# A change to a kernel

A Trainium2 kernel in raw Bass. Each change is traced through the code before it is run; then its result is given, and at the end why.

## The inputs

The reference program's inputs, by name, type and shape:

~~~text
L0_attn_a_x: float32 [8, 256, 128]
L0_attn_a_Wq: float32 [128, 1024]
L0_attn_a_Wk: float32 [128, 1024]
L0_attn_a_Wv: float32 [128, 1024]
L0_attn_a_Wo: float32 [1024, 128]
L0_attn_a_bo: float32 [128]
L0_attn_b_W_in: float32 [772, 128]
L0_attn_b_conv_w: float32 [512, 4]
L0_attn_b_conv_b: float32 [512]
L0_attn_b_dt_bias: float32 [4]
L0_attn_b_A_log: float32 [4]
L0_attn_b_D: float32 [4]
L0_attn_b_norm_w: float32 [256]
L0_attn_b_W_out: float32 [128, 256]
L0_ffn_shared_w1: float32 [512, 128]
L0_ffn_shared_w2: float32 [128, 512]
L0_ffn_experts_w1: float32 [8, 512, 128]
L0_ffn_experts_w2: float32 [8, 128, 512]
L0_ffn_gate_w: float32 [8, 128]
~~~

## The kernel

This version passes the check below. Parts that the changes do not touch are left out, as marked.

~~~python
from contextlib import ExitStack
import numpy as np
import concourse.bass as bass
from concourse import mybir
from concourse.alu_op_type import AluOpType as ALU
F32 = mybir.dt.float32
BF16 = mybir.dt.bfloat16
I32 = mybir.dt.int32
U32 = mybir.dt.uint32
ACT = mybir.ActivationFunctionType
AX = mybir.AxisListType
P = 128
B, N, D = 8, 256, 128
T = B * N // P
TB = N // P
H, DH = 16, 64
PAIRS = H // 2
EPS = 1e-5
SCALE = DH ** -0.5
LARGE = 3.0e38
def phase_semaphore(nc, sems, name):
    sems.append(nc.alloc_semaphore(name))
    return sems[-1]
def end_phase(nc, sems):
# ... lines 25 to 54 stand in the diff
        def sem(name):
            return phase_semaphore(nc, sems, name)
        wq = sb("wq", [P, H * DH])
        wk = sb("wk", [P, H * DH])
        wv = sb("wv", [P, H * DH])
        wo = sb("wo", [P, PAIRS, D])
        bo = sb("bo", [P, D])
        ident = sb("ident", [P, P])
        rel_i = sb("rel_i", [P, QW], I32)
        rel = sb("rel", [P, QW])
        relm = sb("relm", [P, QW])
        bias = sb("bias", [P, H, QW])
        XB = sb("XB", [P, T, D])
        stats = sb("stats", [P, TB, 6])
        mv = sb("mv", [P, TB, 2])
        veps = sb("veps", [P, TB])
        half = sb("half", [P, TB])
        rstd = sb("rstd", [P, TB])
        xn = sb("xn", [P, TB, D])
        xT = sb("xT", [P, N])
        qT = sb("qT", [P, PAIRS, N])
        kT = sb("kT", [P, PAIRS, N])
        V = sb("V", [P, TB, H, DH + 1])
        S = sb("S", [P, 4, QW])
        low = sb("low", [P, 4, 2])
        E = sb("E", [P, 4, QW])
        ET = sb("ET", [P, 2, 2, QW])
        rden = sb("rden", [P, 2, 4])
        O = sb("O", [P, TB, H * DH])
        OT = sb("OT", [P, PAIRS, N])
# ... lines 85 to 97 stand in the diff
        bias_ok = sem("bias_ok")
        xb_ok = sem("xb_ok")
        mean_ok = sem("mean_ok")
        stat_ok = sem("stat_ok")
        var_ok = sem("var_ok")
        rstd_ok = sem("rstd_ok")
        xn_ok = sem("xn_ok")
        s_ok = sem("s_ok")
        low_ok = sem("low_ok")
        e_ok = sem("e_ok")
        et_ps = sem("et_ps")
        et_even = sem("et_even")
        et_odd = sem("et_odd")
# ... lines 111 to 140 stand in the diff
                sp.wait_ge(clear_ok, 1)
                for layer in range(LAYERS):
                    sp.dma_start(dram[f"slots{layer}"].rearrange("(t p) d -> p t d", p=P), clear[:, :, :])\
                      .then_inc(later_in, 16)
                sp.wait_ge(later_in, 16 * (len(w) + LAYERS))
            @block.gpsimd
            def _(pool):
                pool.dma_start(bo[:, :], dram["bo"].rearrange("(a d) -> a d", a=1).broadcast_to([P, D]))\
                    .then_inc(bo_in, 16)
                pool.memset(ident[:, :], 1.0).then_inc(consts, 1)
                pool.wait_ge(consts, 1)
# ... lines 152 to 154 left out
                pool.memset(V[:, :, :, DH:DH + 1], 1.0).then_inc(consts, 1)
                pool.iota(rel_i[:, 0:P], [[-1, P]], base=0, channel_multiplier=1).then_inc(consts, 1)
                pool.iota(rel_i[:, P:QW], [[-1, N]], base=P, channel_multiplier=1).then_inc(consts, 1)
                pool.wait_ge(consts, 6)
                pool.tensor_copy(rel[:, :], rel_i[:, :]).then_inc(consts, 1)
                pool.wait_ge(consts, 7)
                pool.affine_select(out=relm[:, 0:P], in_=rel[:, 0:P], compare_op=ALU.is_ge, fill=-1e33,
                                   base=0, pattern=[[-1, P]], channel_multiplier=1).then_inc(consts, 1)
                pool.affine_select(out=relm[:, P:QW], in_=rel[:, P:QW], compare_op=ALU.is_ge, fill=-1e33,
                                   base=P, pattern=[[-1, N]], channel_multiplier=1).then_inc(consts, 1)
                pool.wait_ge(consts, 9)
                root = np.float32((2.0 ** 8) ** (1.0 / H))
                slopes = (np.float32(1.0) / root ** np.arange(1, H + 1, dtype=np.float32)) / np.float32(SCALE)
# ... lines 168 to 179 stand in the diff
                pool.memset(clear[:, :, :], 0.0).then_inc(consts, 1)
# ... lines 181 to 194 stand in the diff
                        dve.bn_aggr(mv[:, t, :], stats[:, t, :]).then_inc(mean_ok, 1)
                    dve.wait_ge(mean_ok, b * 4 + 4)
# ... lines 197 to 219 stand in the diff
                            for h in (2 * p, 2 * p + 1):
                                dve.wait_ge(bias_ok, h + 1)
                                dve.wait_ge(s_ok, b * H + h + 1)
# ... lines 223 to 229 stand in the diff
                                        ALU.add, ALU.min, low[:, h % 4, q:q + 1])
                                last.then_inc(low_ok, 1)
                        elif step == "turn":
                            dve.wait_ge(et_ps, b * H + 2 * p + 2)
                            if p >= 2:
                                dve.wait_ge(o_ps, b * PAIRS + p - 1)
                            dve.tensor_copy(ET[:, p % 2, 1, :], turned[1][:, 0:QW]).then_inc(et_odd, 1)
                        elif step == "values":
                            dve.wait_ge(o_ps, b * PAIRS + p + 1)
                            ov = O_ps[:, 0:4 * (DH + 1)].rearrange("p (h t d) -> p t h d", h=2, t=TB)
                            dve.reciprocal(rden[:, p % 2, :].rearrange("p (t h) -> p t h", t=TB),
                                           ov[:, :, :, DH]).then_inc(rden_ok, 1)
                            dve.wait_ge(rden_ok, b * PAIRS + p + 1)
                            for t in range(TB):
                                last = dve.tensor_tensor(
                                    O[:, t, P * p:P * p + P].rearrange("p (h d) -> p h d", h=2),
                                    ov[:, t, :, 0:DH],
# ... lines 247 to 296 stand in the diff
                            for h in (2 * p, 2 * p + 1):
                                act.wait_ge(low_ok, b * H + h + 1)
                                if h >= 4:
                                    act.wait_ge(et_ps, b * H + h - 3)
                                for q, (c0, c1) in enumerate(((0, P), (P, QW))):
                                    last = act.activation(E[:, h % 4, c0:c1], S[:, h % 4, c0:c1], ACT.Exp,
                                                          bias=low[:, h % 4, q:q + 1], scale=-1.0)
                                last.then_inc(e_ok, 1)
                        elif step == "turn":
                            act.wait_ge(et_ps, b * H + 2 * p + 1)
                            if p >= 2:
                                act.wait_ge(o_ps, b * PAIRS + p - 1)
# ... lines 309 to 373 stand in the diff
                            pe.wait_ge(et_odd, b * PAIRS + p + 1)
                            for e in range(2):
                                h = 2 * p + e
                                for t in range(TB):
                                    c = (2 * e + t) * (DH + 1)
                                    for k in range(t + 1):
                                        last = pe.matmul(O_ps[:, c:c + DH + 1],
                                                         ET[:, p % 2, e, P * (t + k):P * (t + k) + P],
                                                         V[:, k, h, :], start=(k == 0), stop=(k == t))
# ... lines 383 to 405 stand in the diff
                                    last = pe.matmul(O_ps[:, D * t:D * t + D], OT[:, c, P * t:P * t + P],
# ... lines 407 to 421 stand in the diff
NSLOT = 2 * B * N // P + E_N - 1
LAYERS = 2
ROW = D + 2
RESULTS = 2 * T * P
def slot_steps(eng, step, end):
    for j in range(7):
        step(j, j)
    with eng.Fori(0, 7) as i:
        for u in range(7, 11):
            step(i * 4 + u, u)
    for j in range(35, end):
# ... lines 433 to 435 left out
def ffn_phase(nc, sems, dram, X, w, layer):
    GROUP = 4
    GROUPS = T // GROUP
    with ExitStack() as ctx:
        def sb(name, shape, dt=F32):
            return ctx.enter_context(nc.sbuf_tensor(f"f{layer}_{name}", shape, dt))
        def sem(name):
            return phase_semaphore(nc, sems, f"f{layer}_{name}")
        stats = sb("stats", [P, T, 6])
# ... lines 445 to 449 left out
        xT = sb("xT", [P, T * P])
# ... lines 451 to 479 left out
        after = sb("after", [1, NSLOT, E_N])
# ... lines 481 to 491 left out
        bank = [ctx.enter_context(nc.psum_tensor(f"f{layer}_bank{i}", [P, 512], F32)) for i in range(8)]
# ... lines 493 to 496 left out
        xn_ok = sem("xn_ok")
        copied = sem("copied")
        xT_ps = sem("xT_ps")
        xT_ok = sem("xT_ok")
# ... lines 501 to 521 left out
        y_ps = sem("y_ps")
# ... lines 523 to 527 left out
        slots, results = dram[f"slots{layer}"], dram[f"results{layer}"]
        J = NSLOT
        def add_results(eng, g, s, done):
            eng.wait_ge(so_ok, GROUPS)
            eng.wait_ge(back[g], 16)
            for k in range(2):
                eng.tensor_tensor(X[:, s, :], X[:, s, :], Y[:, s, k, :], ALU.add).then_inc(done, 1)
                eng.wait_ge(done, 2 * g + k + 1)
        with nc.Block() as block:
            @block.sync
            def _(sp):
                def load(j, n):
                    sp.dma_start(xg[:, n % 4, :], slots[bass.ds(j * P, P), :]).then_inc(xg_in[n % 4], 16)
                def step(j, n):
                    if n + 4 < J:
                        sp.wait_ge(tag_ok, j + 1)
                        load(j + 4, n)
                sp.wait_ge(sent, 16 * 2 * T)
                for j in range(4):
                    load(j, j)
                slot_steps(sp, step, J)
                for n in range(4):
                    sp.wait_ge(y_out[n], 16 * ((J + 3 - n) // 4))
                for g in range(GROUPS):
                    s = slice(GROUP * g, GROUP * g + GROUP)
                    sp.dma_start(Y[:, s, :, :], results[0:RESULTS, :].rearrange("(p t k) d -> p t k d", p=P, k=2)
                                 [:, s, :, :]).then_inc(back[g], 16)
            @block.gpsimd
            def _(pool):
# ... lines 557 to 561 left out
                def reciprocal_root(g):
                    pool.wait_ge(mean_ok, 2 * GROUP * (g + 1))
                    s = slice(GROUP * g, GROUP * g + GROUP)
                    pool.tensor_scalar(veps[:, s], mv[:, s, 1], EPS, None, ALU.add).then_inc(veps_ok, 1)
                    pool.wait_ge(veps_ok, g + 1)
                    pool.tensor_tensor(rstd[:, s], veps[:, s], half[:, s], ALU.pow).then_inc(rstd_ok, 1)
                for g in range(GROUPS):
                    reciprocal_root(g)
# ... lines 570 to 585 left out
                for t in range(T):
                    for k in range(2):
                        pool.indirect_dma_start(
                            slots, bass.IndirectOffsetOnAxis(ap=slot_i[:, k, t:t + 1].bitcast(U32), axis=0),
                            xn[:, k, t, :], None).then_inc(sent, 16)
                def step(j, n):
                    pool.wait_ge(y_ok, j + 1)
                    pool.sem_inc(passed, 1)
                    pool.indirect_dma_start(
                        results, bass.IndirectOffsetOnAxis(ap=to[:, n % 4:n % 4 + 1].bitcast(U32), axis=0),
                        yo[:, n % 4, :], None).then_inc(y_out[n % 4], 16)
                slot_steps(pool, step, J)
                for g in range(GROUPS):
                    add_results(pool, g, slice(GROUP * g, GROUP * g + 1), pool_x)
            @block.vector
            def _(dve):
# ... lines 602 to 609 left out
                def row_stats(g):
                    for t in range(GROUP * g, GROUP * g + GROUP):
                        dve.bn_stats(stats[:, t, :], X[:, t, :]).then_inc(mean_ok, 1)
                    dve.wait_ge(mean_ok, 2 * GROUP * g + GROUP)
                    for t in range(GROUP * g, GROUP * g + GROUP):
                        dve.bn_aggr(mv[:, t, :], stats[:, t, :]).then_inc(mean_ok, 1)
                def row_norm(g):
                    dve.wait_ge(rstd_ok, g + 1)
                    for t in range(GROUP * g, GROUP * g + GROUP):
                        last = dve.tensor_scalar(xn[:, 0, t, 0:D], X[:, t, :], mv[:, t, 0:1], rstd[:, t:t + 1],
                                                 ALU.subtract, ALU.mult)
                    last.then_inc(xn_ok, 1)
                row_stats(0)
                for g in range(1, GROUPS):
                    row_stats(g)
                    row_norm(g - 1)
                row_norm(GROUPS - 1)
# ... lines 627 to 630 left out
                for k, choice in enumerate((first, second)):
                    chain(dve.tensor_reduce(best[:, k, :], L[:, :, :], AX.X, ALU.max))
                    chain(dve.tensor_tensor(eq[:, :, :], L[:, :, :], over_experts(best[:, k, :]), ALU.is_equal))
                    chain(dve.tensor_tensor(rank[:, :, :], eq[:, :, :], pr, ALU.mult))
                    chain(dve.tensor_reduce(top[:, k, :], rank[:, :, :], AX.X, ALU.max))
# ... lines 636 to 674 left out
                def weights(j, n):
# ... lines 676 to 678 left out
                    dve.tensor_copy(up[:, n % 2, :], w["e1"][:, bass.ds(start, HID)]).then_inc(up_ok, 1)
# ... lines 680 to 699 left out
            def _(act):
                for g in range(GROUPS):
                    act.wait_ge(xT_ps, g + 1)
                    act.activation(xT[:, 512 * g:512 * g + 512], bank[g][:, :], ACT.Copy).then_inc(xT_ok, 1)
                    s = slice(GROUP * g, GROUP * g + GROUP)
                    act.activation(xn[:, 1, s, 0:D], xn[:, 0, s, 0:D], ACT.Copy).then_inc(copied, 1)
# ... lines 706 to 713 left out
                def step(j, n):
                    if n < J:
                        act.wait_ge(h_ps, j + 1)
                        if n >= 2:
                            act.wait_ge(y_ps, j - 1)
                        act.activation(hT[:, n % 2, :], bank[2 + n % 2][:, :], ACT.Silu).then_inc(h_ok, 1)
                    if n >= 1:
                        act.wait_ge(tag_ok, j)
                        act.wait_ge(y_ps, j)
# ... lines 723 to 726 left out
            def _(pe):
                def logits(g):
                    pe.wait_ge(xT_ok, g + 1)
# ... lines 730 to 751 left out
                for g in range(GROUPS):
                    pe.wait_ge(xn_ok, g + 1)
                    for t in range(GROUP):
                        last = pe.transpose(bank[g][:, P * t:P * t + P], xn[:, 0, GROUP * g + t, 0:D], ident[:, :])
                    last.then_inc(xT_ps, 1)
# ... lines 757 to 778 left out
                def step(j, n):
# ... lines 780 to 792 left out
                    if n >= 1:
# ... lines 794 to 801 left out
                        last.then_inc(y_ps, 1)
# ... lines 803 to 806 left out
NH = 4
HD = 64
CH = NH * HD
TAPS = 4
def mixer_phase(nc, sems, dram, X):
# ... lines 812 to 815 left out
    with ExitStack() as ctx:
        def sb(name, shape, dt=F32):
            return ctx.enter_context(nc.sbuf_tensor(f"m_{name}", shape, dt))
        def sem(name):
            return phase_semaphore(nc, sems, f"m_{name}")
        w_in = sb("w_in", [P, 3 * CH + NH])
# ... lines 822 to 828 left out
        stats = sb("stats", [P, T, 6])
# ... lines 830 to 834 left out
        xT = sb("xT", [P, T * P])
# ... lines 836 to 868 left out
        bank = [ctx.enter_context(nc.psum_tensor(f"m_bank{i}", [P, 512], F32)) for i in range(8)]
# ... lines 870 to 875 left out
        xn_ok = sem("xn_ok")
        xT_ps = sem("xT_ps")
        xT_ok = sem("xT_ok")
# ... lines 879 to 907 left out
        y_ps = sem("y_ps")
# ... lines 909 to 915 left out
        o_ps = sem("o_ps")
        x_ok = sem("x_ok")
        with nc.Block() as block:
            @block.sync
            def _(sp):
                for name, tile in (("w_in", w_in), ("conv_w", conv_w), ("conv_b", conv_b), ("norm_w", norm_w),
                                   ("w_out", w_out)):
                    sp.dma_start(tile[:], dram[name]).then_inc(w_ok, 16)
                for name, tile in (("dt_bias", dt_bias), ("a_log", a_log), ("d_skip", d_skip)):
                    sp.dma_start(tile[:, :], dram[name].broadcast_to([P, NH])).then_inc(p_in, 16)
                sp.wait_ge(rows_ok, 1)
                sp.dma_start(dram["cum_rows"], cum_rows[:, :]).then_inc(rows_out, 16)
                sp.wait_ge(rows_out, 16)
# ... lines 929 to 934 left out
            def _(pool):
# ... lines 936 to 950 left out
                def segments(g):
                    if not (isinstance(g, int) and g == 0):
                        pool.wait_ge(decay_ok, g * ROWS)
                        pool.wait_ge(y_ps, g)
# ... lines 955 to 971 left out
                def mean_square(g):
                    pool.wait_ge(msq_ok, g + 1)
                    pool.wait_ge(x_ok, g * GT + 1)
# ... lines 975 to 978 left out
                def turn(g, has_next):
# ... lines 980 to 987 left out
            def _(dve):
# ... lines 989 to 996 left out
                with dve.Fori(0, T) as t:
                    dve.bn_stats(stats[:, bass.ds(t, 1), :], X[:, bass.ds(t, 1), :]).then_inc(stat, 1)
                dve.wait_ge(stat, T)
                for t in range(T):
                    dve.bn_aggr(mv[:, t, :], stats[:, t, :]).then_inc(stat, 1)
                n = 2 * T
                dve.wait_ge(stat, n)
                dve.tensor_scalar(veps[:, :], mv[:, :, 1], EPS, None, ALU.add).then_inc(var_ok, 1)
                dve.wait_ge(rstd_ok, 1)
                with dve.Fori(0, T) as t:
                    dve.tensor_scalar(xn[:, bass.ds(t, 1), :], X[:, bass.ds(t, 1), :], mv[:, bass.ds(t, 1), 0],
                                      rstd[:, bass.ds(t, 1)], ALU.subtract, ALU.mult).then_inc(xn_ok, 1)
                for g in range(2):
                    dve.wait_ge(xT_ps, 2 * g + 2)
                    dve.tensor_copy(xT[:, 512 * (2 * g + 1):512 * (2 * g + 2)], bank[2 * g + 1][:, :])\
                       .then_inc(xT_ok, 1)
# ... lines 1013 to 1019 left out
                dve.tensor_scalar(onep[:, :, :], small[:, :, :], 1.0, None, ALU.add).then_inc(onep_ok, 1)
# ... lines 1021 to 1040 left out
                def convolve(g):
                    for c in range(4):
                        dve.wait_ge(tap_ok, (g * 4 + c) * 2 + 2)
                        for k in range(TAPS - 1):
                            a = acc[:, c, :].rearrange("p (r l) -> p r l", r=ROWS)
                            dve.scalar_tensor_tensor(out=a, in0=U[:, c, :, k:k + N], scalar=conv_w[:, c, k:k + 1],
                                                     in1=a, op0=ALU.mult, op1=ALU.add).then_inc(conv, 1)
# ... lines 1048 to 1052 left out
                dve.sem_inc(y1_ok, 1)
                dve.sem_inc(x_ok, 1)
                def turn(g, has_next):
# ... lines 1056 to 1081 left out
                    for q in range(ROWS):
                        dve.wait_ge(y_ps, g + 1)
# ... lines 1084 to 1091 left out
                    dve.tensor_scalar(msq[:, :], ssq[:, :], 1.0 / CH, EPS, ALU.mult, ALU.add).then_inc(msq_ok, 1)
                    dve.wait_ge(yr_ok, g + 1)
                    dve.wait_ge(o_ps, g + 1)
                    for t in range(GT):
                        Xt = X[:, bass.ds(g * GT + t, 1), :].rearrange("p a d -> p (a d)")
                        dve.scalar_tensor_tensor(out=Xt, in0=bank[6][:, D * t:D * t + D], scalar=yr[:, t:t + 1],
                                                 in1=Xt, op0=ALU.mult, op1=ALU.add).then_inc(x_ok, 1)
# ... lines 1099 to 1102 left out
            def _(act):
                for g in range(2):
                    act.wait_ge(xT_ps, 2 * g + 1)
                    act.activation(xT[:, 1024 * g:1024 * g + 512], bank[2 * g][:, :], ACT.Copy).then_inc(xT_ok, 1)
# ... lines 1107 to 1112 left out
                def taps(g):
                    for c in range(4):
                        act.wait_ge(xbc_ps, g * 4 + c + 1)
                        ps = bank[(0, 1, 2, 7)[c]][:, :]
                        act.activation(U[:, c, :, TAPS - 1:TAPS - 1 + N], ps.rearrange("p (r l) -> p r l", r=ROWS),
                                       ACT.Copy).then_inc(tap_ok, 1)
# ... lines 1119 to 1131 left out
                act.sem_inc(ssq_ok, 1)
                def turn(g, has_next):
# ... lines 1134 to 1136 left out
                    for q in range(ROWS):
                        act.wait_ge(x_ps, g * ROWS + q + 1)
                        act.wait_ge(xdt_ok, g * ROWS + q + 1)
                        act.activation(xs[:, q * TB:q * TB + TB, :], bank[q][:, :].rearrange("p (t c) -> p t c", t=TB),
                                       ACT.Copy).then_inc(xs_ok, 1)
# ... lines 1142 to 1145 left out
                    for t in range(GT):
                        act.wait_ge(yg_ok, g * ROWS + t // TB + 1)
# ... lines 1148 to 1157 left out
            def _(pe):
                pe.wait_ge(consts, 9)
                pe.wait_ge(xn_ok, T)
                for t in range(T):
                    last = pe.transpose(bank[t // 4][:, P * (t % 4):P * (t % 4) + P], xn[:, t, :], ident[:, :])
                    if t % 4 == 3:
                        last.then_inc(xT_ps, 1)
                pe.wait_ge(xT_ok, 4)
# ... lines 1166 to 1170 left out
                def project(g):
                    for c in range(4):
                        pe.matmul(bank[(0, 1, 2, 7)[c]][:, :], w_in[:, CH + P * c:CH + P * c + P],
                                  xT[:, bass.ds(g * ROWS * N, ROWS * N)], start=True, stop=True).then_inc(xbc_ps, 1)
# ... lines 1175 to 1188 left out
                def turn(g, has_next):
# ... lines 1190 to 1215 left out
                    last.then_inc(y_ps, 1)
# ... lines 1217 to 1222 left out
                    pe.wait_ge(x_ok, g * GT + 1)
# ... lines 1224 to 1227 left out
                    last.then_inc(o_ps, 1)
# ... lines 1229 to 1232 left out
def hybrid_kernel(nc, dram, out, phases="afmf"):
    dram = dict(dram)
    for layer in range(LAYERS):
        dram[f"slots{layer}"] = nc.dram_tensor(f"slots{layer}", [NSLOT * P, ROW], F32).ap()
        dram[f"results{layer}"] = nc.dram_tensor(f"results{layer}", [RESULTS + NSLOT * P, D], F32).ap()
    dram["cum_rows"] = nc.dram_tensor("cum_rows", [T * NH, P], F32).ap()
    with ExitStack() as ctx:
        X = ctx.enter_context(nc.sbuf_tensor("X", [P, T, D], F32))
# ... lines 1241 to 1244 left out
        for phase in phases:
            if phase == "a":
                attention_phase(nc, sems, dram, X, w)
            elif phase == "f":
                ffn_phase(nc, sems, dram, X, w, layer)
                layer += 1
            elif phase == "m":
                mixer_phase(nc, sems, dram, X)
            end_phase(nc, sems)
        with nc.Block() as block:
            @block.sync
            def _(sp):
                sp.dma_start(out.rearrange("(t p) d -> p t d", p=P), X[:, :, :]).then_inc(stored, 16)
                sp.wait_ge(stored, 16)
# ... lines 1259 to 1275 left out
def kernel(**inputs):
# ... lines 1277 to 1280 left out
    dram = {n[3:]: nc.dram_tensor(n, list(a.shape), F32, kind="ExternalInput").ap() for n, a in arrays.items()}
# ... lines 1282 to 1285 left out
~~~

## The check

Each version is built for the chip and then run in the instruction-level simulator with its race detector on. The run must end, and the outputs must be finite and agree with the reference within bounds. A version can fail by a data race, a semaphore race, a deadlock, NaN or inf, wrong values, a read of memory that it has not written, or a refusal by the build. The simulator fills memory that was never written with NaN and refuses most reads of bytes that still belong to an earlier tile. The race detector takes semaphore waits and drains, with what follows from them, as order. Queue order serves between TensorE's matmuls and transposes, except in the row-tile case below; on another engine it does not order a compute instruction's write after an earlier compute instruction's read, whatever the distance. It also counts as data races, when nothing orders them, two engines on one PSUM bank and 32-partition quadrant, reads included; two matmuls from different row tiles of one tiling mode into one bank and quadrant; and two Pool instructions in which different Q7 cores both read or both write the same 16 partitions, the cores being counted from each operand's start partition. A wait on an engine's compute instruction covers its earlier compute instructions. Most reads of SBUF or PSUM bytes last written under another tensor's name are refused, padding included.

## Change 1, to the kernel above

~~~diff
--- before.py
+++ after.py
@@ -25,30 +25,31 @@
     nc.clear_and_free_semaphores(sems)
     nc.all_engine_barrier()
     sems.clear()
-def attention_steps(has_next):
+def attention_steps(behind, jobs, ahead):
     s = []
     for p in range(PAIRS):
         s.append(("scores", p))
+        if jobs:
+            s.append(("q", p))
+        if p == 1 and behind:
+            s.append(("project", 0))
         if p >= 1:
             s.append(("turn", p - 1))
         s.append(("exps", p))
+        if jobs:
+            s.append(("k", p))
         if p >= 2:
             s.append(("values", p - 2))
         if p >= 3:
             s.append(("outT", p - 3))
-        if has_next and p == 3:
-            s.append(("stats", 0))
-        if has_next and p == 4:
-            s.append(("norm", 0))
-        if has_next and p == 5:
-            s.append(("xT", 0))
-    jobs = [("job", j) for j in range(20)] if has_next else []
-    s += jobs[0:3] + [("turn", 7), ("values", 6), ("outT", 5)]
-    s += jobs[3:8] + [("values", 7), ("outT", 6)] + jobs[8:16] + [("outT", 7)] + jobs[16:20]
-    return s + [("project", 0)]
+        if ahead and p in (3, 5):
+            s.append(("stats" if p == 3 else "norm", 0))
+    v = [[("v", i)] if jobs else [] for i in range(4)]
+    s += v[0] + [("turn", 7), ("values", 6)] + v[1] + [("outT", 5), ("values", 7)]
+    s += v[2] + [("outT", 6)] + v[3] + [("outT", 7)]
+    return s + ([("xT", 0)] if ahead else []) + ([("project", 1)] if not jobs else [])
 def attention_phase(nc, sems, dram, X, w):
     QW = 3 * P
-    JOBS = 20
     with ExitStack() as ctx:
         def sb(name, shape, dt=F32):
             return ctx.enter_context(nc.sbuf_tensor(name, shape, dt))
@@ -85,13 +86,15 @@
         bank = [ctx.enter_context(nc.psum_tensor(f"bank{i}", [P, 512], F32)) for i in range(8)]
         turned = [bank[4], bank[5]]
         O_ps, side = bank[6], bank[7]
-        job_bank = [bank[7], bank[0], bank[1]]
+        job = bank[3]
+        v_bank = [bank[1], bank[2], bank[3], bank[4]]
         clear = sb("clear", [P, NSLOT, ROW])
         clear_i = sb("clear_i", [P, NSLOT], I32)
         later_in = sem("later_in")
         clear_ok = sem("clear_ok")
         x_in = sem("x_in")
-        w_in = sem("w_in")
+        x_rest = sem("x_rest")
+        w_in = {name: sem(f"{name}_in") for name in ("wq", "wk", "wv")}
         wo_in = sem("wo_in")
         bo_in = sem("bo_in")
         consts = sem("consts")
@@ -111,30 +114,36 @@
         o_ps = sem("o_ps")
         rden_ok = sem("rden_ok")
         o_ok = sem("o_ok")
-        side_ps = sem("side_ps")
-        side_ok = sem("side_ok")
-        job_ps = sem("job_ps")
-        job_act = sem("job_act")
-        job_dve = sem("job_dve")
+        outT_ps = sem("outT_ps")
+        outT_ok = sem("outT_ok")
+        xT_ps = sem("xT_ps")
+        xT_ok = sem("xT_ok")
+        q_ps = sem("q_ps")
+        q_ok = sem("q_ok")
+        k_ps = sem("k_ps")
+        k_ok = sem("k_ok")
+        v_ps = sem("v_ps")
+        v_even = sem("v_even")
+        v_odd = sem("v_odd")
         y_ps = sem("y_ps")
         x_ok = sem("x_ok")
         passed = sem("passed")
-        STEPS = attention_steps(True)
-        LAST = attention_steps(False)
-        SIDES = PAIRS + 1
-        def side_index(step, p, steps):
-            return 3 if step == "xT" else p + (p > 2 and steps is STEPS)
-        TURN_BEFORE_JOB = {0: 4, 3: 5, 9: 6, 18: 7}
-        JOB_BEFORE_TURN = {5: 0, 6: 6, 7: 15}
+        def v_part(i):
+            return V[:, i // 2, 8 * (i % 2):8 * (i % 2) + 8, 0:DH]
+        def rows(run, eng):
+            run(0, attention_steps(False, True, True))
+            with eng.Fori(1, B - 2) as b:
+                run(b, attention_steps(True, True, True))
+            run(B - 2, attention_steps(True, True, False))
+            run(B - 1, attention_steps(True, False, False))
         with nc.Block() as block:
             @block.sync
             def _(sp):
-                for g in range(2):
-                    sp.dma_start(X[:, 8 * g:8 * g + 8, :],
-                                 dram["x"].rearrange("(t p) d -> p t d", p=P)[:, 8 * g:8 * g + 8, :])\
-                      .then_inc(x_in, 16)
-                    if g == 0:
-                        sp.wait_ge(x_in, 16)
+                x_tiles = dram["x"].rearrange("(t p) d -> p t d", p=P)
+                sp.dma_start(X[:, 0:2 * TB, :], x_tiles[:, 0:2 * TB, :]).then_inc(x_in, 16)
+                for name, tile in (("wq", wq), ("wk", wk), ("wv", wv)):
+                    sp.dma_start(tile[:, :], dram[name]).then_inc(w_in[name], 16)
+                sp.dma_start(X[:, 2 * TB:T, :], x_tiles[:, 2 * TB:T, :]).then_inc(x_rest, 16)
                 sp.dma_start(wo[:, :, :], dram["wo"].rearrange("(c p) d -> p c d", p=P)).then_inc(wo_in, 16)
                 for name in w:
                     sp.dma_start(w[name][:, :], dram[name]).then_inc(later_in, 16)
@@ -168,12 +177,14 @@
                 def reciprocal_root(b):
                     pool.wait_ge(var_ok, b + 1)
                     pool.tensor_tensor(rstd[:, :], veps[:, :], half[:, :], ALU.pow).then_inc(rstd_ok, 1)
-                reciprocal_root(0)
+                for b in range(2):
+                    reciprocal_root(b)
                 for h in range(H):
                     pool.tensor_scalar(bias[:, h, :], relm[:, :], float(slopes[h]), None, ALU.mult)\
                         .then_inc(bias_ok, 1)
                 pool.wait_ge(bo_in, 16)
-                pool.wait_ge(x_in, 32)
+                pool.wait_ge(x_in, 16)
+                pool.wait_ge(x_rest, 16)
                 pool.tensor_tensor(XB[:, :, :], X[:, :, :],
                                    bo[:, :].rearrange("p (a d) -> p a d", a=1).broadcast_to([P, T, D]),
                                    ALU.add).then_inc(xb_ok, 1)
@@ -181,14 +192,13 @@
                 pool.iota(clear_i[:, :], [[P, NSLOT]], base=RESULTS, channel_multiplier=1).then_inc(consts, 1)
                 pool.wait_ge(consts, 11)
                 pool.tensor_copy(clear[:, :, D], clear_i[:, :]).then_inc(clear_ok, 1)
-                with pool.Fori(1, B) as b:
+                with pool.Fori(2, B) as b:
                     reciprocal_root(b)
             @block.vector
             def _(dve):
                 def row_stats(b):
                     for t in range(TB):
                         dve.bn_stats(stats[:, t, :], X[:, bass.ds(b * TB + t, 1), :]).then_inc(mean_ok, 1)
-                    dve.wait_ge(x_in, 32)
                     dve.wait_ge(mean_ok, b * 4 + 2)
                     dve.sem_inc(passed, 1)
                     for t in range(TB):
@@ -197,23 +207,20 @@
                     dve.tensor_scalar(veps[:, :], mv[:, :, 1], EPS, None, ALU.add).then_inc(var_ok, 1)
                 def row_norm(b):
                     dve.wait_ge(rstd_ok, b + 1)
+                    if not (isinstance(b, int) and b == 0):
+                        dve.wait_ge(xT_ps, b)
                     for t in range(TB):
                         last = dve.tensor_scalar(xn[:, t, :], X[:, bass.ds(b * TB + t, 1), :],
                                                  mv[:, t, 0:1], rstd[:, t:t + 1], ALU.subtract, ALU.mult)
                     last.then_inc(xn_ok, 1)
-                def project_out(b, j):
-                    if j % 2 == 0:
-                        return
-                    dve.wait_ge(job_ps, b * JOBS + j + 1)
-                    copy_job(dve.tensor_copy, j).then_inc(job_dve, 1)
-                def copy_job(copy, j):
-                    ps = job_bank[j % 3]
-                    if j < 16:
-                        dst = qT if j % 4 in (0, 3) else kT
-                        return copy(dst[:, j // 2, :], ps[:, 0:N])
-                    t, half_v = (j - 16) // 2, (j - 16) % 2
-                    return copy(V[:, t, 8 * half_v:8 * half_v + 8, 0:DH],
-                                ps[:, :].rearrange("p (h d) -> p h d", d=DH))
+                def k_out(b, p, ps):
+                    dve.wait_ge(k_ps, b * PAIRS + p + 1)
+                    dve.tensor_copy(kT[:, p, :], ps[:, 0:N]).then_inc(k_ok, 1)
+                def v_out(b, i):
+                    if i % 2:
+                        dve.wait_ge(v_ps, b * 4 + i + 1)
+                        dve.tensor_copy(v_part(i), v_bank[i][:, :].rearrange("p (h d) -> p h d", d=DH))\
+                           .then_inc(v_odd, 1)
                 def run(b, steps):
                     for step, p in steps:
                         if step == "scores":
@@ -223,7 +230,7 @@
                                 if h >= 4:
                                     dve.wait_ge(e_ok, b * H + h - 3)
                                 dve.sem_inc(passed, 1)
-                                sc = bank[2 * (p % 2) + h % 2]
+                                sc = bank[h % 3]
                                 for q, (c0, c1) in enumerate(((0, P), (P, QW))):
                                     last = dve.tensor_tensor_reduce(
                                         S[:, h % 4, c0:c1], sc[:, c0:c1], bias[:, h, c0:c1], -SCALE, LARGE,
@@ -247,50 +254,46 @@
                                     rden[:, p % 2, 2 * t:2 * t + 2].rearrange("p (h a) -> p h a", a=1)
                                     .broadcast_to([P, 2, DH]), ALU.mult)
                             last.then_inc(o_ok, 1)
+                            if p == PAIRS - 1 and ("v", 0) in steps:
+                                v_out(b + 1, 1)
+                        elif step == "v" and p == 3:
+                            v_out(b + 1, p)
+                        elif step == "k":
+                            k_out(b + 1, p, job)
                         elif step == "stats":
-                            row_stats(b + 1)
+                            row_stats(b + 2)
                         elif step == "norm":
-                            row_norm(b + 1)
-                        elif step == "job":
-                            project_out(b + 1, p)
+                            row_norm(b + 2)
                         elif step == "project":
-                            dve.wait_ge(y_ps, b + 1)
+                            r = b - 1 + p
+                            dve.wait_ge(y_ps, r + 1)
                             dve.wait_ge(xb_ok, 1)
-                            dve.tensor_tensor(X[:, bass.ds(b * TB, TB), :],
+                            dve.tensor_tensor(X[:, bass.ds(r * TB, TB), :],
                                               O_ps[:, 0:TB * D].rearrange("p (t d) -> p t d", t=TB),
-                                              XB[:, bass.ds(b * TB, TB), :], ALU.add).then_inc(x_ok, 1)
-                dve.sem_inc(x_ok, 1)
+                                              XB[:, bass.ds(r * TB, TB), :], ALU.add).then_inc(x_ok, 1)
                 dve.wait_ge(x_in, 16)
-                row_stats(0)
-                row_norm(0)
-                for j in range(JOBS):
-                    project_out(0, j)
-                with dve.Fori(0, B - 1) as b:
-                    run(b, STEPS)
-                run(B - 1, LAST)
+                for b in range(2):
+                    row_stats(b)
+                    row_norm(b)
+                for p in range(PAIRS):
+                    k_out(0, p, turned[1])
+                for i in range(4):
+                    v_out(0, i)
+                dve.wait_ge(x_rest, 16)
+                rows(run, dve)
             @block.scalar
             def _(act):
-                act.dma_start(wq[:, :], dram["wq"]).then_inc(w_in, 16)
-                act.wait_ge(w_in, 16)
-                act.dma_start(wk[:, :], dram["wk"]).then_inc(w_in, 16)
-                act.wait_ge(w_in, 32)
-                act.dma_start(wv[:, :], dram["wv"]).then_inc(w_in, 16)
-                def job_out(b, j):
-                    if j % 2:
-                        return
-                    act.wait_ge(job_ps, b * JOBS + j + 1)
-                    ps = job_bank[j % 3]
-                    if j < 16:
-                        dst = qT if j % 4 in (0, 3) else kT
-                        act.activation(dst[:, j // 2, :], ps[:, 0:N], ACT.Copy).then_inc(job_act, 1)
-                    else:
-                        t, half_v = (j - 16) // 2, (j - 16) % 2
-                        act.activation(V[:, t, 8 * half_v:8 * half_v + 8, 0:DH],
-                                       ps[:, :].rearrange("p (h d) -> p h d", d=DH), ACT.Copy)\
-                           .then_inc(job_act, 1)
-                def side_out(b, step, p, dst, steps):
-                    act.wait_ge(side_ps, b * SIDES + side_index(step, p, steps) + 2)
-                    act.activation(dst, side[:, 0:N], ACT.Copy).then_inc(side_ok, 1)
+                def q_out(b, p):
+                    act.wait_ge(q_ps, b * PAIRS + p + 1)
+                    act.activation(qT[:, p, :], job[:, 0:N], ACT.Copy).then_inc(q_ok, 1)
+                def v_out(b, i):
+                    if i % 2 == 0:
+                        act.wait_ge(v_ps, b * 4 + i + 1)
+                        act.activation(v_part(i), v_bank[i][:, :].rearrange("p (h d) -> p h d", d=DH), ACT.Copy)\
+                           .then_inc(v_even, 1)
+                def xT_out(b):
+                    act.wait_ge(xT_ps, b + 1)
+                    act.activation(xT[:, :], side[:, 0:N], ACT.Copy).then_inc(xT_ok, 1)
                 def run(b, steps):
                     for step, p in steps:
                         if step == "exps":
@@ -309,65 +312,77 @@
                             act.activation(ET[:, p % 2, 0, :], turned[0][:, 0:QW], ACT.Copy)\
                                .then_inc(et_even, 1)
                         elif step == "outT":
-                            side_out(b, step, p, OT[:, p, :], steps)
+                            act.wait_ge(outT_ps, b * PAIRS + p + 1)
+                            act.activation(OT[:, p, :], side[:, 0:N], ACT.Copy).then_inc(outT_ok, 1)
+                        elif step == "q":
+                            q_out(b + 1, p)
+                        elif step == "v" and p == 2:
+                            act.wait_ge(o_ps, b * PAIRS + PAIRS)
+                            v_out(b + 1, 0)
+                            v_out(b + 1, 2)
                         elif step == "xT":
-                            side_out(b, step, p, xT[:, :], steps)
-                        elif step == "job":
-                            job_out(b + 1, p)
-                act.wait_ge(side_ps, 1)
-                act.activation(xT[:, :], side[:, 0:N], ACT.Copy).then_inc(side_ok, 1)
-                for j in range(JOBS):
-                    job_out(0, j)
-                with act.Fori(0, B - 1) as b:
-                    run(b, STEPS)
-                run(B - 1, LAST)
+                            xT_out(b + 2)
+                xT_out(0)
+                for p in range(PAIRS):
+                    q_out(0, p)
+                for i in range(4):
+                    v_out(0, i)
+                xT_out(1)
+                rows(run, act)
             @block.tensor
             def _(pe):
-                def transposes_x():
+                def transposes_x(b):
+                    pe.wait_ge(xn_ok, b + 1)
                     for t in range(TB):
                         last = pe.transpose(side[:, P * t:P * t + P], xn[:, t, :], ident[:, :])
-                    last.then_inc(side_ps, 1)
-                def job_free(b, j):
-                    pe.wait_ge(job_dve if j % 2 else job_act, b * (JOBS // 2) + j // 2 + 1)
-                def job(b, j):
-                    if j >= 3:
-                        job_free(b, j - 3)
-                    ps = job_bank[j % 3]
-                    if j < 16:
-                        c = j // 2
-                        w = wq if j % 4 in (0, 3) else wk
-                        pe.matmul(ps[:, 0:N], w[:, P * c:P * c + P], xT[:, :], start=True, stop=True)\
-                          .then_inc(job_ps, 1)
-                    else:
-                        t, half_v = (j - 16) // 2, (j - 16) % 2
-                        pe.matmul(ps[:, :], xT[:, P * t:P * t + P], wv[:, 512 * half_v:512 * half_v + 512],
-                                  start=True, stop=True).then_inc(job_ps, 1)
+                    last.then_inc(xT_ps, 1)
+                def q_chunk(b, p):
+                    pe.matmul(job[:, 0:N], wq[:, P * p:P * p + P], xT[:, :], start=True, stop=True)\
+                      .then_inc(q_ps, 1)
+                def k_chunk(b, p, ps):
+                    pe.matmul(ps[:, 0:N], wk[:, P * p:P * p + P], xT[:, :], start=True, stop=True)\
+                      .then_inc(k_ps, 1)
+                def v_quarter(b, i):
+                    pe.matmul(v_bank[i][:, :], xT[:, P * (i // 2):P * (i // 2) + P],
+                              wv[:, 512 * (i % 2):512 * (i % 2) + 512], start=True, stop=True).then_inc(v_ps, 1)
                 def run(b, steps):
+                    behind = ("project", 0) in steps
+                    jobs = ("v", 0) in steps
+                    ahead = ("xT", 0) in steps
                     for step, p in steps:
                         if step == "scores":
                             if p == 0:
-                                for j in (17, 18, 19):
-                                    job_free(b, j)
-                            if p >= 2:
-                                pe.wait_ge(low_ok, b * H + 2 * p - 2)
+                                pe.wait_ge(q_ok, (b + 1) * PAIRS)
+                                pe.wait_ge(k_ok, (b + 1) * PAIRS)
                             for h in (2 * p, 2 * p + 1):
-                                rows = slice(DH * (h % 2), DH * (h % 2) + DH)
-                                sc = bank[2 * (p % 2) + h % 2]
-                                pe.matmul(sc[:, 0:P], qT[rows, p, 0:P], kT[rows, p, 0:P], start=True, stop=True)
-                                pe.matmul(sc[:, P:QW], qT[rows, p, P:N], kT[rows, p, :], start=True, stop=True)\
+                                if h >= 3:
+                                    pe.wait_ge(low_ok, b * H + h - 2)
+                                elif h == 1:
+                                    pe.wait_ge(v_even, b * 2 + 1)
+                                elif h == 2:
+                                    pe.wait_ge(v_odd, b * 2 + 1)
+                                r = slice(DH * (h % 2), DH * (h % 2) + DH)
+                                sc = bank[h % 3]
+                                pe.matmul(sc[:, 0:P], qT[r, p, 0:P], kT[r, p, 0:P], start=True, stop=True)
+                                pe.matmul(sc[:, P:QW], qT[r, p, P:N], kT[r, p, :], start=True, stop=True)\
                                   .then_inc(s_ok, 1)
                         elif step == "turn":
                             for h in (2 * p, 2 * p + 1):
                                 pe.wait_ge(e_ok, b * H + h + 1)
                                 if p >= 1:
                                     pe.wait_ge(et_odd if h % 2 else et_even, b * PAIRS + p)
+                                elif h == 0:
+                                    pe.wait_ge(v_odd, b * 2 + 2)
                                 for k in range(3):
                                     last = pe.transpose(turned[h % 2][:, P * k:P * k + P],
                                                         E[:, h % 4, P * k:P * k + P], ident[:, :])
                                 last.then_inc(et_ps, 1)
                         elif step == "values":
                             if p == 0:
-                                pe.wait_ge(x_ok, b + 1)
+                                if behind:
+                                    pe.wait_ge(x_ok, b)
+                                pe.wait_ge(v_even, b * 2 + 2)
+                                pe.wait_ge(v_odd, b * 2 + 2)
                             else:
                                 pe.wait_ge(o_ok, b * PAIRS + p)
                             pe.wait_ge(et_even, b * PAIRS + p + 1)
@@ -383,23 +398,40 @@
                             last.then_inc(o_ps, 1)
                         elif step == "outT":
                             pe.wait_ge(o_ok, b * PAIRS + p + 1)
-                            pe.wait_ge(side_ok, b * SIDES + side_index(step, p, steps) + 1)
-                            if p in JOB_BEFORE_TURN and steps is STEPS:
-                                job_free(b + 1, JOB_BEFORE_TURN[p])
+                            if p >= 1:
+                                pe.wait_ge(outT_ok, b * PAIRS + p)
+                            elif jobs:
+                                pe.wait_ge(xT_ok, b + 2)
+                            else:
+                                pe.wait_ge(outT_ok, b * PAIRS)
                             for t in range(TB):
                                 last = pe.transpose(side[:, P * t:P * t + P], O[:, t, P * p:P * p + P], ident[:, :])
-                            last.then_inc(side_ps, 1)
+                            last.then_inc(outT_ps, 1)
                         elif step == "xT":
-                            pe.wait_ge(xn_ok, b + 2)
-                            pe.wait_ge(side_ok, b * SIDES + side_index(step, p, steps) + 1)
-                            transposes_x()
-                        elif step == "job":
-                            if p in TURN_BEFORE_JOB:
-                                pe.wait_ge(side_ok, b * SIDES + side_index("outT", TURN_BEFORE_JOB[p], steps) + 2)
-                            job(b + 1, p)
+                            pe.wait_ge(outT_ok, b * PAIRS + PAIRS)
+                            transposes_x(b + 2)
+                        elif step == "q":
+                            if p == 0:
+                                pe.wait_ge(xT_ok, b + 2)
+                                pe.wait_ge(v_even, b * 2 + 2)
+                            else:
+                                pe.wait_ge(k_ok, (b + 1) * PAIRS + p)
+                            q_chunk(b + 1, p)
+                        elif step == "k":
+                            pe.wait_ge(q_ok, (b + 1) * PAIRS + p + 1)
+                            k_chunk(b + 1, p, job)
+                        elif step == "v":
+                            if p == 0:
+                                pe.wait_ge(low_ok, b * H + H)
+                            elif p == 2:
+                                pe.wait_ge(k_ok, (b + 2) * PAIRS)
+                            elif p == 3:
+                                pe.wait_ge(et_even, b * PAIRS + PAIRS)
+                            v_quarter(b + 1, p)
                         elif step == "project":
-                            pe.wait_ge(side_ok, b * SIDES + SIDES + (steps is STEPS))
-                            pe.wait_ge(o_ok, b * PAIRS + PAIRS)
+                            r = b - 1 + p
+                            pe.wait_ge(outT_ok, r * PAIRS + PAIRS)
+                            pe.wait_ge(o_ok, r * PAIRS + PAIRS)
                             pe.wait_ge(wo_in, 16)
                             for t in range(TB):
                                 for c in range(PAIRS):
@@ -407,15 +439,19 @@
                                                      wo[:, c, :], start=(c == 0), stop=(c == PAIRS - 1))
                             last.then_inc(y_ps, 1)
                 pe.wait_ge(consts, 9)
-                pe.wait_ge(xn_ok, 1)
-                transposes_x()
-                pe.wait_ge(side_ok, 1)
-                pe.wait_ge(w_in, 48)
-                for j in range(JOBS):
-                    job(0, j)
-                with pe.Fori(0, B - 1) as b:
-                    run(b, STEPS)
-                run(B - 1, LAST)
+                transposes_x(0)
+                pe.wait_ge(xT_ok, 1)
+                for p in range(PAIRS):
+                    pe.wait_ge(*((w_in["wq"], 16) if p == 0 else (q_ok, p)))
+                    q_chunk(0, p)
+                    pe.wait_ge(*((w_in["wk"], 16) if p == 0 else (k_ok, p)))
+                    k_chunk(0, p, turned[1])
+                pe.wait_ge(w_in["wv"], 16)
+                pe.wait_ge(q_ok, PAIRS)
+                for i in range(4):
+                    v_quarter(0, i)
+                transposes_x(1)
+                rows(run, pe)
 E_N = 8
 HID = 512
 HC = HID // P
~~~

### Trace

1. Hunks in order.
- `attention_steps(behind, jobs, ahead)`: new step order with q, k, v, and project delayed one row.
- Banks: `job` = 3, `v_bank` = 1, 2, 3, 4. Turned stays 4 and 5, O_ps 6, side 7. New `x_rest` and three weight semaphores.
- Side and job semaphores become outT, xT, q, k, v_ps and v_even/v_odd. `rows` replaces the old loop.
- SP loads X tiles 0-3, wq, wk, wv, then tiles 4-15.
- Pool runs two roots up front, waits both X loads, and loops rows 2..7.
- DVE: stats/norm run two rows ahead; k_out, v_out; score bank `h % 3`; project at `r = b - 1 + p`; the initial `sem_inc(x_ok)` goes.
- ACT: q_out, v_out, xT_out, outT; weight DMAs go.
- PE: matching matmuls and waits.

2. Row coverage. `run(0)` has no behind; the Fori gives b=1..5; then 6 without ahead and 7 without jobs. xT/stats/norm for b+2 cover rows 2..7, jobs for b+1 cover 1..7, and the preamble makes x̂ᵀ of rows 0 and 1. Projects: r=0..6 from rows 1..7, plus `("project", 1)` in row 7 for r=7. Pool roots: 0, 1, then 2..7. All counts agree.

3. Loads. Preamble `row_stats` 0 and 1 read X tiles 0..3, exactly `X[:, 0:2 * TB, :]`, after `x_in` 16. The other DMA writes tiles 4..15, and DVE waits `x_rest` before `rows`. Pool waits both before XB. Each weight has its own semaphore, waited at 16 by PE, so no intermediate count of two DMAs can satisfy a wait. Xᵀ project writes wait `xb_ok`, which follows Pool's read of X.

4. Preamble on DVE. Does `row_stats(1)` overwrite mv while `row_norm(0)` reads it? Its bn_aggr follows `wait_ge(mean_ok, 6)`, met by bn_stats issued after row_norm(0), and such a wait covers earlier DVE instructions. veps row 1: `rstd_ok` 1 was waited. rstd row 1: Pool waits var_ok 2, after row_norm(0). xn row 1: `xT_ps` 1. In the rows, row b+2 waits xT_ps b+2, which is the transposes of row b+1. Closed.

5. Preamble on PE. q goes to bank 3 behind `q_ok` p; k goes to bank 5 behind `k_ok` p. v quarters use 1, 2, 3, 4; bank 3 is guarded by `q_ok` 8. `transposes_x(1)` reuses side after xT_ok 1, and ACT overwrites xT only at xT_ps 2, after the v matmuls that read xT. DVE reaches k_out after row_norm(1), which needs xT_ps 1, a PE instruction ahead of any k wait. No cycle.

6. Score banks. Old banks had the parity of h; `bank[h % 3]` alternates K=64 row tiles: bank 0 gets h=0 (partitions 0-63), h=3 (64-127), h=6. Is this two row tiles in one bank without order? The Trainium skill's PSUM page says different row tiles may not access one bank together. h=3 waits `low_ok, b*H+1`; that increment follows DVE's read of h=0, which waited `s_ok` b*16+1 on h=0's last matmul. h=9 waits b*16+7, met after h=6. Thus a semaphore chain orders each reuse, not only the queue. Across rows: h=15 used bank 0, and PE's v 0 waits `low_ok, b*H + H` before the next row's h=0. h=1 waits `v_even` 2b+1 (quarter 0, bank 1), h=2 waits `v_odd` 2b+1 (quarter 1, bank 2). Closed.

7. Job bank 3. q 0 waits `v_even` 2b+2, which is quarter 2 of row b read out by ACT, and `xT_ok` b+2 (rows 0..b+1 copied). q p waits k_ok (b+1)*8+p, the copy of k p-1. k p waits q_ok (b+1)*8+p+1. Quarter 2 waits k_ok (b+2)*8. For b=0, p=0, k_ok goes 8 to 9 and q 1 waits 9. ACT and DVE therefore never share the bank.

8. qT/kT overwritten under the current row? q p is issued after scores p, so `q_ps` covers those matmuls, and ACT writes only `qT[:, p, :]`. k is the same. The next row's scores 0 waits q_ok and k_ok at (b+1)*8: both complete.

9. Turned banks. Quarter 3 in bank 4 waits et_even b*8+8. The next row's h=0 turn waits v_odd at 2b+2 for its own b, the copy of quarter 3. Bank 5 at p=0, h=1 has no new wait: is it free? The previous row's values 7 waited `et_odd, b*PAIRS + p + 1` on DVE's last read; in row 0, scores 0 waited k_ok 8, covering the preamble's use. Closed.

10. V. ACT's quarters 0 and 2 are copied after `o_ps` b*8+8; DVE's quarter 1 is copied after values 7 on DVE, which waited the same, and quarter 3 later. v_ps values: row b+1, i=1 waits 4b+6, met by PE's v 1, which precedes values 7. Values 0 of the next row waits both v_even and v_odd at 2b+2 in its own b. The ones column is disjoint and covered by consts 9.

11. Side bank 7. outT 0 with jobs waits xT_ok b+2: for b=6, run(5) brought it to 8, equal. b=7 waits outT_ok 56. p≥1 waits outT_ok b*8+p. xT waits outT_ok b*8+8, then xn_ok b+3. xT in SBUF is overwritten after xT_ps b+3, behind quarter 3 in PE order. Closed.

12. Delayed project. PE at row b waits outT_ok b*8 and o_ok b*8, writes O_ps; DVE waits y_ps b; values 0 waits `x_ok, b`. With the initial increment removed, b projects are done at that point: equal. Row 0 skips it, nothing having used bank 6. OT of row b is written by ACT only after outT_ps issued behind project(b-1). O of row b is written after o_ps of values 0, behind all old outT reads. Row 7's project 1 waits o_ok 64, y_ps reaches 8.

13. S, low, E, ET, rden at a row start, where the h≥4 or p≥2 waits are skipped. DVE's s_ok wait follows PE's turn 7, which waited e_ok of head 15, so S and low are free. ACT's low_ok wait chains to the same PE point for E. ET is behind values 7. rden[0] is covered by values 7's o_ok wait, rden[1] by project's.

14. Deadlock, middle trip p=4. PE: scores 4 (low_ok up to head 6), q 4 (k 3 copied), turn 3, k 4, values 2, outT 1. ACT: q 4, turn 3, exps 4 (et_ps of turn 2), outT 1. DVE: scores 4, turn 3 (o_ps of values 1), k 4, values 2. Each wait points to an earlier step of the other engine. Tail: PE v0, turn 7, values 6, v1, outT 5, values 7, v2, outT 6, v3, outT 7, xT; ACT's v work stands at v2, after outT 5; DVE's quarter 1 needs v1, already issued. PE's v3 needs ACT turn 7, earlier. xn of row b+2 is done at p=5, with Pool's root needing only var_ok. No cycle.

15. Semaphore races: each compute semaphore here (q, k, xT, outT, v_even, v_odd, x_ok) has one incrementing engine, and each wait names a definite instruction. Operands keep legal engines: PSUM is read by ACT and DVE only, matmul outputs are at most 512 fp32 columns.

16. Forecast: no fault found. The riskiest new access is the row-tile alternation in `bank[h % 3]`, closed by `pe.wait_ge(low_ok, b * H + h - 2)` and, across rows, by `pe.wait_ge(low_ok, b * H + H)`. The version should pass.

Verdict before the run: it passes the check (chance of passing: 90 in 100).

### Result

The version passed the check.

## Why change 1 passed

A near version failed with a data race:

~~~text
PsumBankConflict: PSUM bank conflict (core 0): DVE READ(bank3) and the earlier PE WRITE(bank3) both use PSUM bank 3, partitions 0-31, and nothing orders them: the earlier instruction is PE instruction #35 and engine DVE is only synchronized with PE instructions through #34.
Prior Instruction I-1647 :  PE Matmult wait:S[k_ok]>=9 out=[dt.float32@bank3_set:[[512, 128], [1, 256]]] in=[dt.float32@xT_set:[[256, 128], [1, 256]], dt.float32@wq_set+128:[[1024, 128], [1, 128]]] start_tensor_calc=True stop_tensor_calc=True tile_size=(128, 128) tile_position=(0, 0)  update:S[q_ps]++1
[cut]
~~~

From that version to this one:

~~~diff
--- before.py
+++ after.py
@@ -231,5 +231,5 @@
                                     dve.wait_ge(e_ok, b * H + h - 3)
                                 dve.sem_inc(passed, 1)
-                                sc = bank[2 * (p % 2) + h % 2]
+                                sc = bank[h % 3]
                                 for q, (c0, c1) in enumerate(((0, P), (P, QW))):
                                     last = dve.tensor_tensor_reduce(
~~~

The easiest break is the split of banks between scores and the interleaved projections. `job = bank[3]` now receives a `q_chunk` and a `k_chunk` for every `p` of every row but the last, so score heads must stay in banks 0 to 2. PE writes them with `sc = bank[h % 3]`, and DVE must read with the same expression. It does.

The near version differs only in DVE's line, `sc = bank[2 * (p % 2) + h % 2]`. Heads 0, 1 and 2 still map to banks 0, 1 and 2. At p=1, head 3 gives bank 3, while PE wrote that head into bank 0. PE's order is scores 1, then `("q", 1)`. The matmul in the message waits `k_ok` >= 9, which is `(b + 1) * PAIRS + p` with b=0, p=1, so it is that q write. DVE is synchronized only through PE #34, likely head 3's last score matmul, and the q write is #35. Nothing orders the pair.

The rule is that two engines may not be in one PSUM bank and quadrant unordered. The message states it, and the Trainium skill's PSUM page says the same of the hardware. In the old kernel the four-bank formula was safe because PE used it too and bank 3 held no projection. Passing on a chip is not run.

The trace in hindsight. The forecast was right. Steps 6 and 7 decided it: scores rotate through banks 0 to 2 behind `low_ok`, and bank 3 alternates q and k behind `q_ok` and `k_ok`. Step 7's "q 1 waits 9" recounts correctly and matches the message. Neither step says outright that DVE's score bank must equal PE's, which is what the near version broke; step 1 only lists the line.

Step 3 is false in "Xᵀ project writes wait `xb_ok`": the project step writes X, not the transpose. The other counts hold on recount, among them `low_ok` 7 for head 9, `outT_ok` 56 and `xT_ok` 8. The result settles the row-tile and deadlock doubts for the simulator only.

To carry over. When a change reduces the rotation of score banks to free one for another job, evaluate the bank expression on the writer and on the reader for the first few heads, and confirm that both agree and never name the freed bank.
